# A change to a kernel

A Trainium2 kernel in Tile for eight cores. Each change is traced through the code before it is run; then its result is given, and at the end why.

## The inputs

From the reference program:

~~~python
kernel_name = 'mk_flamingo_gated_d2_seqx_r4_d7c4d1'
~~~

The reference program's inputs, by name, type and shape, before any split over the cores:

~~~text
x: bfloat16 [4, 1024, 256]
ctx_768: bfloat16 [4, 77, 192]
g_xattn: bfloat16 [2]
g_ffn: bfloat16 [2]
L0_xattn_Wq: bfloat16 [256, 256]
L0_xattn_bq: bfloat16 [256]
L0_xattn_Wk: bfloat16 [192, 256]
L0_xattn_bk: bfloat16 [256]
L0_xattn_Wv: bfloat16 [192, 256]
L0_xattn_bv: bfloat16 [256]
L0_ffn_gate_w: bfloat16 [8, 256]
L0_ffn_w1: bfloat16 [8, 512, 256]
L0_ffn_w2: bfloat16 [8, 256, 512]
L0_ffn_w3: bfloat16 [8, 512, 256]
L1_xattn_Wq: bfloat16 [256, 1024]
L1_xattn_Wk: bfloat16 [192, 1024]
L1_xattn_Wv: bfloat16 [192, 1024]
L1_xattn_Wo: bfloat16 [1024, 256]
L1_xattn_bo: bfloat16 [256]
L1_ffn_gate_w: bfloat16 [8, 256]
L1_ffn_w_gate: bfloat16 [8, 1024, 256]
L1_ffn_w_up: bfloat16 [8, 1024, 256]
L1_ffn_w_down: bfloat16 [8, 256, 1024]
~~~

## The kernel

This version passes the check below. Parts that the changes do not touch are left out, as marked.

~~~python
import numpy as np
from concourse import mybir
from concourse.kernels.custom_comms.operand import DstId, remote_transfer
from concourse.libnrt import PhysicalAddress, get_dma_mask_from_physical, logical_to_physical_core_id
BF = mybir.dt.bfloat16
F32 = mybir.dt.float32
ALU = mybir.AluOpType
ACTF = mybir.ActivationFunctionType
AX = mybir.AxisListType
GROUP = [list(range(8))]
P = 128
NT = 4
D = 256
LK = 77
HEADS = 16
LEVELS = 5
T = 32
EPS = 1e-5
def input_shard_spec():
    b = ("core_a", "core_b")
    return {
        "x": (b, "hbm", None),
        "ctx_768": (b, None, None),
        "L1_ffn_w_gate": ("hbm", None, None),
        "L1_ffn_w_up": ("hbm", None, None),
        "L1_ffn_w_down": ("hbm", None, None),
    }
def _route(arm, rank):
    lg = arm.logical
    src = logical_to_physical_core_id(lg, arm.node_id_4, trn_type="TRN2")
    dst = logical_to_physical_core_id(lg - lg % 8 + rank, arm.node_id_4, trn_type="TRN2")
    pa = PhysicalAddress.from_phys(dst)
    mask = get_dma_mask_from_physical(src, dst)
    return DstId(rid=pa.rid, pnc=pa.pnc), [e for e in range(16) if mask >> e & 1]
def _mask(engines):
    return sum(1 << e for e in engines)
def kernel(tc, ins, outs):
    nc = tc.nc
    V, A, G, PE = nc.vector, nc.scalar, nc.gpsimd, nc.tensor
    def full(k):
        t = ins[k]
        return t[tuple(slice(None) for _ in t.shape)]
# ... lines 43 to 50 left out
    ):
        def psA():
            return pa_pool.tile([P, 2, 512], F32, name="psa")
        def psB(dtype=F32):
            return pb_pool.tile([P, 512 if dtype == F32 else 1024], dtype, name="psb", tag="psb")
        xb = ap.tile([P, NT, D], BF, name="xb")
        nc.sync.dma_start(out=xb[:], in_=full("x").flatten_outer_dims().rearrange("(n p) d -> p n d", p=P))
        ctx = ap.tile([LK, 192], BF, name="ctx")
        A.dma_start(out=ctx[:], in_=full("ctx_768").flatten_outer_dims())
        def load_c(k, n, eng):
            t = wp.tile([P, 2, n], BF, name=k)
            eng.dma_start(out=t[:, 0, :], in_=ins[k][0:128, :])
            eng.dma_start(out=t[:64, 1, :], in_=ins[k][128:192, :])
            return t
        wk0 = load_c("L0_xattn_Wk", 256, A)
        bqk = cp.tile([P, 2, 2], BF, name="bqk")
# ... lines 67 to 69 left out
        wq0T = wp.tile([P, 2, D], BF, name="wq0T")
        nc.sync.dma_start_transpose(out=wq0T[:], in_=full("L0_xattn_Wq"))
        xT = ap.tile([P, 2, 512], BF, name="xT")
        nc.sync.dma_start_transpose(out=xT[:], in_=full("x").flatten_outer_dims())
        wv0 = load_c("L0_xattn_Wv", 256, A)
        bv = cp.tile([1, D], BF, name="bv")
        G.dma_start(out=bv[:], in_=full("L0_xattn_bv").unsqueeze(0))
        gin = cp.tile([P, 4], BF, name="gin")
        G.dma_start(out=gin[:, 0:2], in_=full("g_xattn").partition_broadcast(P))
        G.dma_start(out=gin[:, 2:4], in_=full("g_ffn").partition_broadcast(P))
        gws = cp.tile([8, 2, D], BF, name="gws")
        G.dma_start(out=gws[:, 0, :], in_=full("L0_ffn_gate_w"))
        G.dma_start(out=gws[:, 1, :], in_=full("L1_ffn_gate_w"))
        bo = cp.tile([1, D], BF, name="bo")
        G.dma_start(out=bo[:], in_=full("L1_xattn_bo").unsqueeze(0))
        def wbuf(shape, name):
            return bp.tile(shape, BF, name=name, tag="wbuf")
        w1T, w3T, w2T = [], [], []
        for e in range(8):
            if e % 2 == 0:
                a1 = wbuf([P, 2, 2, 512], f"w1T{e}")
                a3 = wbuf([P, 2, 2, 512], f"w3T{e}")
                a2 = wbuf([P, 2, 4, D], f"w2T{e}")
# ... lines 93 to 95 left out
            nc.sync.dma_start_transpose(out=w1T[e], in_=ins["L0_ffn_w1"][e])
            nc.sync.dma_start_transpose(out=w3T[e], in_=ins["L0_ffn_w3"][e])
            nc.sync.dma_start_transpose(out=w2T[e], in_=ins["L0_ffn_w2"][e])
        wk1 = load_c("L1_xattn_Wk", 1024, nc.sync)
        wv1 = load_c("L1_xattn_Wv", 1024, nc.sync)
        wq1T = wp.tile([P, 8, D], BF, name="wq1T")
        nc.sync.dma_start_transpose(out=wq1T[:], in_=full("L1_xattn_Wq"))
        wo1 = wp.tile([P, 8, D], BF, name="wo1")
        nc.sync.dma_start(out=wo1[:], in_=full("L1_xattn_Wo").rearrange("(t p) d -> p t d", p=P))
        wgT = [wbuf([P, 2, 1024], f"wgT{e}") for e in range(4)]
        wuT = [wbuf([P, 2, 1024], f"wuT{e}") for e in range(4)]
        wdT = [wbuf([P, 8, D], f"wdT{e}") for e in range(4)]
        for e in range(4):
# ... lines 109 to 111 left out
        identf = cp.tile([P, P], F32, name="identf")
        G.memset(identf[:], 0.0)
        G.affine_select(out=identf[:], in_=identf[:], compare_op=ALU.not_equal, fill=1.0,
                        base=0, pattern=[[-1, P]], channel_multiplier=1)
        ident = cp.tile([P, P], BF, name="ident")
        V.tensor_copy(out=ident[:], in_=identf[:])
        ones = cp.tile([P, P], BF, name="ones")
        V.memset(ones[:], 1.0)
        onesm = cp.tile([P, P], F32, name="onesm")
        V.memset(onesm[:], 1.0 / D)
        tri = cp.tile([P, P], BF, name="tri")
        G.affine_select(out=tri[:], in_=ones[:], compare_op=ALU.is_gt, fill=0.0,
                        base=0, pattern=[[1, P]], channel_multiplier=-1)
        iota256 = cp.tile([P, D], F32, name="iota256")
        G.iota(iota256[:], pattern=[[1, D]], base=0, channel_multiplier=0, allow_small_or_imprecise_dtypes=True)
        iob = cp.tile([P, D], BF, name="iob")
        V.tensor_copy(out=iob[:], in_=iota256[:])
        mhalf = cp.tile([P, NT], F32, name="mhalf")
        V.memset(mhalf[:], -0.5)
        tg = cp.tile([P, 4], F32, name="tg")
        A.activation(out=tg[:], in_=gin[:], func=ACTF.Tanh)
        def rstd_of(mv):
            ve = kp.tile([P, NT], F32, name="ve")
            G.tensor_scalar(out=ve[:], in0=mv[:, :, 1], scalar1=EPS, scalar2=None, op0=ALU.add)
            rs = kp.tile([P, NT], F32, name="rstd")
            G.tensor_tensor(out=rs[:], in0=ve[:], in1=mhalf[:], op=ALU.pow)
            return rs
        def stats(src):
            st = kp.tile([P, NT, 6], F32, name="bnst")
            mv = kp.tile([P, NT, 2], F32, name="bnmv")
            for i in range(NT):
                V.bn_stats(out=st[:, i, :], in_=src[:, i, :])
                V.bn_aggr(out=mv[:, i, :], in_=st[:, i, :])
            return mv, rstd_of(mv)
        ctxT = ap.tile([P, 2, LK], BF, name="ctxT")
        pt = psB(BF)
        PE.transpose(out=pt[:, 0:LK], in_=ctx[:, 0:128], identity=ident[:LK, :LK])
        PE.transpose(out=pt[:64, 128:128 + LK], in_=ctx[:, 128:192], identity=ident[:LK, :LK])
        V.tensor_copy(out=ctxT[:, 0, :], in_=pt[:, 0:LK])
        V.tensor_copy(out=ctxT[:64, 1, :], in_=pt[:64, 128:128 + LK])
        CK = ((0, 128), (1, 64))
# ... lines 153 to 157 left out
        kf = ap.tile([P, 2, LK], F32, name="kf")
        khl = ap.tile([P, 2, 2, LK], BF, name="khl")
# ... lines 160 to 162 left out
        V.tensor_copy(out=khl[:, 0], in_=kf[:])
        V.tensor_tensor(out=khl[:, 1], in0=kf[:], in1=khl[:, 0], op=ALU.subtract)
        bqr = ap.tile([P, 2, P], BF, name="bqr")
# ... lines 166 to 173 left out
        bbc = ap.tile([P, LK], F32, name="bbc")
        V.tensor_copy(out=bbc[:], in_=pb[:, 0:LK])
# ... lines 176 to 183 left out
        Af = ap.tile([P, 2, LK], F32, name="Af")
        V.tensor_copy(out=Af[:], in_=pA[:, 0:256].rearrange("p (t k) -> p t k", t=2)[:, :, 0:LK])
# ... lines 186 to 188 left out
        Ac = ap.tile([P, 2, LK], F32, name="Ac")
        V.tensor_tensor(out=Ac[:], in0=Af[:], in1=pm[:, 0:LK].unsqueeze(1).to_broadcast([P, 2, LK]), op=ALU.subtract)
        Ahl = ap.tile([P, 2, 2, LK], BF, name="Ahl")
        V.tensor_copy(out=Ahl[:, 0], in_=Ac[:])
        V.tensor_tensor(out=Ahl[:, 1], in0=Ac[:], in1=Ahl[:, 0], op=ALU.subtract)
# ... lines 194 to 197 left out
        vf = ap.tile([LK, D], F32, name="vf")
        A.copy(out=vf[:], in_=pv[:LK, 0:D])
        _, rstd0 = stats(xb)
        pS = psB()
        for i in range(NT):
            n = 0
# ... lines 204 to 208 left out
        lg = ap.tile([P, NT, LK], F32, name="lg")
# ... lines 210 to 212 left out
        nmx = kp.tile([P, NT], F32, name="nmx")
        V.tensor_reduce(out=nmx[:], in_=lg[:], axis=AX.X, op=ALU.max, negate=True)
        ex = ap.tile([P, NT, LK], F32, name="ex")
        sm = kp.tile([P, NT], F32, name="sm")
        for i in range(NT):
            A.activation(out=ex[:, i, :], in_=lg[:, i, :], func=ACTF.Exp, bias=nmx[:, i:i + 1], accum_out=sm[:, i:i + 1])
        rs = kp.tile([P, NT], F32, name="rs")
        V.reciprocal(out=rs[:], in_=sm[:])
        V.tensor_scalar(out=rs[:], in0=rs[:], scalar1=tg[:, 0:1], scalar2=None, op0=ALU.mult)
        pe_ = psB()
        for i in range(NT):
            PE.transpose(out=pe_[:LK, i * 128:(i + 1) * 128], in_=ex[:, i, :], identity=identf[:])
        eT = ap.tile([LK, 512], F32, name="eT")
        V.tensor_copy(out=eT[:], in_=pe_[:LK, :])
        acc = ap.tile([P, NT, D], F32, name="acc")
        for j in range(2):
            po = psB()
            for i in (2 * j, 2 * j + 1):
                o = po[:, (i % 2) * D:(i % 2 + 1) * D]
                PE.matmul(o, lhsT=eT[:, i * 128:(i + 1) * 128], rhs=vf[:], start=True, stop=True)
                V.scalar_tensor_tensor(out=acc[:, i, :], in0=o, scalar=rs[:, i:i + 1], in1=xb[:, i, :],
                                       op0=ALU.mult, op1=ALU.add)
        gwT = cp.tile([P, 2, 2, 8], F32, name="gwT")
        pt = psB(BF)
        for l in range(2):
            for dt in range(2):
                PE.transpose(out=pt[:, (l * 2 + dt) * 8:(l * 2 + dt + 1) * 8], in_=gws[:, l, dt * 128:(dt + 1) * 128],
                             identity=ident[:8, :8])
        V.tensor_copy(out=gwT[:].rearrange("p l t e -> p (l t e)"), in_=pt[:, 0:32])
        def normalize(mv, rstd, src, dst, dst_b=None):
            for i in range(NT):
                V.tensor_scalar(out=dst[:, i, :], in0=src[:, i, :], scalar1=mv[:, i, 0:1], scalar2=rstd[:, i:i + 1],
                                op0=ALU.subtract, op1=ALU.mult)
                if dst_b is not None:
                    A.copy(out=dst_b[:, i, :], in_=dst[:, i, :])
        def transpose_f32(src, dst_b, dst_f):
            for i in range(NT):
                p = psB()
                for dt in range(2):
                    PE.transpose(out=p[:, dt * 128:(dt + 1) * 128], in_=src[:, i, dt * 128:(dt + 1) * 128],
                                 identity=identf[:])
                pr = p[:, 0:256].rearrange("p (t k) -> p t k", t=2)
                if dst_b is not None:
                    A.copy(out=dst_b[:, :, i * 128:(i + 1) * 128], in_=pr)
                if dst_f is not None:
                    V.tensor_copy(out=dst_f[:, :, i * 128:(i + 1) * 128], in_=pr)
        def gate_logits(xnTf, l):
            p = psB()
            for i in range(NT):
                for dt in range(2):
                    PE.matmul(p[:, i * 8:(i + 1) * 8], lhsT=xnTf[:, dt, i * 128:(i + 1) * 128], rhs=gwT[:, l, dt, :],
                              start=dt == 0, stop=dt == 1)
            return p
        xn = ap.tile([P, NT, D], F32, name="xn", tag="f4", bufs=3)
        xnTf = ap.tile([P, 2, 512], F32, name="xnTf", tag="f4", bufs=3)
        xnT = ap.tile([P, 2, 512], BF, name="xnT")
# ... lines 269 to 272 left out
        gl = ap.tile([P, NT, 8], F32, name="gl")
        V.tensor_copy(out=gl[:].rearrange("p n e -> p (n e)"), in_=pg[:, 0:32])
        m8 = ap.tile([P, NT, 8], F32, name="m8")
        i8 = ap.tile([P, NT, 8], mybir.dt.uint32, name="i8")
# ... lines 277 to 279 left out
        i8f = ap.tile([P, NT, 2], F32, name="i8f")
        V.tensor_copy(out=i8f[:], in_=i8[:, :, 0:2])
        d12 = kp.tile([P, NT], F32, name="d12")
        V.tensor_tensor(out=d12[:], in0=m8[:, :, 1], in1=m8[:, :, 0], op=ALU.subtract)
        e12 = kp.tile([P, NT], F32, name="e12")
        A.activation(out=e12[:], in_=d12[:], func=ACTF.Exp)
        den = kp.tile([P, NT], F32, name="den")
        V.tensor_scalar(out=den[:], in0=e12[:], scalar1=1.0, scalar2=None, op0=ALU.add)
        wt = ap.tile([P, 2, NT], F32, name="wt")
        V.reciprocal(out=wt[:, 0, :], in_=den[:])
        V.tensor_scalar(out=wt[:, 0, :], in0=wt[:, 0, :], scalar1=tg[:, 2:3], scalar2=None, op0=ALU.mult)
        V.tensor_tensor(out=wt[:, 1, :], in0=wt[:, 0, :], in1=e12[:], op=ALU.mult)
        io8 = iota256[:, 0:8].unsqueeze(1).to_broadcast([P, NT, 8])
        wg = ap.tile([P, NT, 8], F32, name="wg")
        oh = [kp.tile([P, NT, 8], F32, name=f"oh{k}") for k in range(2)]
# ... lines 295 to 297 left out
        V.tensor_tensor(out=wg[:], in0=oh[0][:], in1=oh[1][:], op=ALU.add)
        for e in range(8):
            h = kp.tile([P, 4, 512], BF, name="h0", tag="t4", bufs=4)
            for f in range(4):
# ... lines 302 to 308 left out
                s = kp.tile([P, 512], BF, name="s0")
                A.activation(out=s[:], in_=pp[:, 0, :], func=ACTF.Silu)
                V.tensor_tensor(out=h[:, f, :], in0=pp[:, 1, :], in1=s[:], op=ALU.mult)
            for j in range(2):
                po = psB()
                for i in (2 * j, 2 * j + 1):
                    o = po[:, (i % 2) * D:(i % 2 + 1) * D]
                    for f in range(4):
                        PE.matmul(o, lhsT=h[:, f, i * 128:(i + 1) * 128], rhs=w2T[e][:, f, :], start=f == 0, stop=f == 3)
                    V.scalar_tensor_tensor(out=acc[:, i, :], in0=o, scalar=wg[:, i, e:e + 1], in1=acc[:, i, :],
                                           op0=ALU.mult, op1=ALU.add)
        kT1 = ap.tile([P, 8, LK], BF, name="kT1")
        vT1 = ap.tile([P, 8, LK], BF, name="vT1")
        for wsrc, dst in ((wk1, kT1), (wv1, vT1)):
            for q in range(2):
                p = psB()
                for t in range(4):
                    it = q * 4 + t
                    for c, n in CK:
                        PE.matmul(p[:, t * 128:t * 128 + LK], lhsT=wsrc[:n, c, it * 128:(it + 1) * 128], rhs=ctxT[:n, c, :],
                                  start=c == 0, stop=c == 1)
                A.copy(out=dst[:, q * 4:(q + 1) * 4, :], in_=p[:].rearrange("p (t k) -> p t k", t=4)[:, :, 0:LK])
        A1 = ap.tile([P, 2, HEADS, LK], BF, name="A1")
        for dt in range(2):
            for q in range(4):
                for par in range(2):
                    p = psB()
                    for t in range(2):
                        hh = q * 4 + t * 2 + par
                        lo = par * 64
                        PE.matmul(p[:, t * 128:t * 128 + LK], lhsT=wq1T[lo:lo + 64, hh // 2, dt * 128:(dt + 1) * 128],
                                  rhs=kT1[lo:lo + 64, hh // 2, :], start=True, stop=True)
                    A.mul(out=A1[:, dt, :, :].rearrange("p (q t r) k -> p q r t k", q=4, t=2)[:, q, par],
                          in_=p[:, 0:256].rearrange("p (t k) -> p t k", t=2)[:, :, 0:LK], mul=0.125)
        vo_d = nc.dram_tensor("vo_scratch", [HEADS, LK, D], BF)
        vo77 = [wbuf([LK, 8, D], f"vo77{u}") for u in range(2)]
        for q in range(4):
            for par in range(2):
                p = psB()
                for t in range(2):
                    hh = q * 4 + t * 2 + par
                    lo = par * 64
                    PE.matmul(p[:LK, t * D:(t + 1) * D], lhsT=vT1[lo:lo + 64, hh // 2, :], rhs=wo1[lo:lo + 64, hh // 2, :],
                              start=True, stop=True)
                A.copy(out=vo77[q // 2][:].rearrange("k (q t r) d -> k q r t d", q=2, t=2)[:, q % 2, par],
                       in_=p[:LK, :].rearrange("p (t d) -> p t d", t=2))
        for u in range(2):
            A.dma_start(out=vo_d[u * 8:(u + 1) * 8, :, :].rearrange("h k d -> k h d"), in_=vo77[u][:])
        JT = 10
        JL = HEADS * LK - 9 * 128
        vo = ap.tile([P, JT, D], BF, name="vo")
        vflat = vo_d[:, :, :].rearrange("h k d -> (h k) d")
        A.dma_start(out=vo[:, 0:9, :], in_=vflat[0:1152, :].rearrange("(t p) d -> p t d", p=P))
        A.dma_start(out=vo[:JL, 9, :], in_=vflat[1152:1232, :])
        mv, rstd = stats(acc)
        xn2 = ap.tile([P, NT, D], BF, name="xn2")
        normalize(mv, rstd, acc, xn2)
        xn2T = ap.tile([P, 2, 512], BF, name="xn2T")
# ... lines 367 to 372 left out
        for i in range(NT):
            at = kp.tile([P, HEADS, LK], BF, name="at")
            for u in range(2):
# ... lines 376 to 382 left out
                mx = kp.tile([P, 8], F32, name="mx")
                V.tensor_reduce(out=mx[:].rearrange("p (b h) -> p b h", b=2), in_=sv, axis=AX.X, op=ALU.max)
                df = kp.tile([P, 8, LK], F32, name="df")
# ... lines 386 to 388 left out
                ee = kp.tile([P, 8, LK], BF, name="ee")
                A.activation(out=ee[:], in_=df[:], func=ACTF.Exp)
                s1 = kp.tile([P, 8], F32, name="s1")
# ... lines 392 to 396 left out
            aT = kp.tile([P, JT, P], BF, name="aT")
# ... lines 398 to 417 left out
        xn3 = ap.tile([P, NT, D], F32, name="xn3", tag="f4", bufs=3)
        xn3b = ap.tile([P, NT, D], BF, name="xn3b")
        normalize(mv, rstd, acc, xn3, xn3b)
        xn3T = ap.tile([P, 2, 512], F32, name="xn3T", tag="f4", bufs=3)
# ... lines 422 to 424 left out
        mx = kp.tile([P, NT], F32, name="mx1")
        V.tensor_reduce(out=mx[:], in_=pgv, axis=AX.X, op=ALU.max)
        ge = ap.tile([P, NT, 8], F32, name="ge")
        V.tensor_tensor(out=ge[:], in0=pgv, in1=mx[:].unsqueeze(2).to_broadcast([P, NT, 8]), op=ALU.subtract)
        A.activation(out=ge[:], in_=ge[:], func=ACTF.Exp)
        sm = kp.tile([P, NT], F32, name="sm1")
        V.tensor_reduce(out=sm[:], in_=ge[:], axis=AX.X, op=ALU.add)
        V.reciprocal(out=sm[:], in_=sm[:])
        aff = ap.tile([P, 2, NT, 4], F32, name="aff")
        V.tensor_tensor(out=aff[:], in0=ge[:].rearrange("p n (g e) -> p g n e", g=2),
                        in1=sm[:].unsqueeze(1).unsqueeze(3).to_broadcast([P, 2, NT, 4]), op=ALU.mult)
        xg = ap.tile([P, 2, NT, D], BF, name="xg")
        ag = ap.tile([P, 2, NT, 4], F32, name="ag")
        ysum = ap.tile([P, 2, NT, D], BF, name="ysum")
        every = [wbuf([P, 2, NT, D], f"every{k}") for k in range(4)]
        for t in every:
            G.memset(t[:].rearrange("p r n d -> p (r n d)").bitcast(F32), 0.0)
        cc_cm = tc.collective(replica_groups=GROUP, shared_outs=[xg[:], ag[:], ysum[:]] + [t[:] for t in every], sems=4)
        cc = cc_cm.__enter__()
        for arm in tc.SwitchCoreId([mybir.EngineType.Pool], n=512):
            r = arm.logical % 8
            tr = []
            for q in (0, 1):
                dst, en = _route(arm, (r & 6) | q)
                mine = en[q * 8:q * 8 + 8]
                tr.append(remote_transfer(dst_ids=[dst], dma_engine_mask=_mask(mine), remote_sem=cc.sems[0].sem,
                                          src=aff[:, q], dst=ag[:, r & 1]))
            cc.remote_dma_fused(tr)
            tr = []
            for q in (0, 1):
                dst, en = _route(arm, (r & 6) | q)
                mine = en[q * 8:q * 8 + 8]
                tr.append(remote_transfer(dst_ids=[dst], dma_engine_mask=_mask(mine), remote_sem=cc.sems[1].sem,
                                          src=xn3b[:], dst=xg[:, r & 1]))
            cc.remote_dma_fused(tr)
        cc.wait_inc(cc.sems[0], 16, acquire=[ag[:]])
        cc.wait_inc(cc.sems[1], 16, acquire=[xg[:]])
        a = ag[:].rearrange("p g n e -> p (g n) e")
        step = 1.0 / T
        thr = ap.tile([P, 4, T], F32, name="thr")
        iot = iota256[:, 0:T].unsqueeze(1).to_broadcast([P, 4, T])
        V.tensor_scalar(out=thr[:], in0=iot, scalar1=step, scalar2=None, op0=ALU.mult)
        lo = ap.tile([P, 4], F32, name="lo")
        V.memset(lo[:], 0.0)
        for lv in range(LEVELS):
            mk = kp.tile([P, 8, 4, T], BF, name="mk")
            for t in range(8):
                V.tensor_tensor(out=mk[:, t], in0=a[:, t, :].unsqueeze(2).to_broadcast([P, 4, T]), in1=thr[:], op=ALU.is_ge)
            pc = psB()
            for t in range(8):
                PE.matmul(pc[:, 0:4 * T], lhsT=ones[:], rhs=mk[:, t].rearrange("p e t -> p (e t)"), start=t == 0, stop=t == 7)
            gk = kp.tile([P, 4, T], F32, name="gk")
            V.tensor_scalar(out=gk[:].rearrange("p e t -> p (e t)"), in0=pc[:, 0:4 * T], scalar1=255.5, scalar2=step,
                            op0=ALU.is_ge, op1=ALU.mult)
            nn = kp.tile([P, 4], F32, name="nn")
            V.tensor_reduce(out=nn[:], in_=gk[:], axis=AX.X, op=ALU.add)
            V.scalar_tensor_tensor(out=lo[:], in0=nn[:], scalar=-step, in1=lo[:], op0=ALU.add, op1=ALU.add)
            if lv < LEVELS - 1:
                step = step / T
                V.scalar_tensor_tensor(out=thr[:], in0=iot, scalar=step, in1=lo[:].unsqueeze(2).to_broadcast([P, 4, T]),
                                       op0=ALU.mult, op1=ALU.add)
        hi = kp.tile([P, 4], F32, name="hi")
        V.tensor_scalar(out=hi[:], in0=lo[:], scalar1=step, scalar2=None, op0=ALU.add)
        m2 = ap.tile([P, 8, 2, 4], BF, name="m2")
        V.tensor_tensor(out=m2[:, :, 0, :], in0=a, in1=hi[:].unsqueeze(1).to_broadcast([P, 8, 4]), op=ALU.is_ge)
        ge_lo = kp.tile([P, 8, 4], BF, name="ge_lo")
        V.tensor_tensor(out=ge_lo[:], in0=a, in1=lo[:].unsqueeze(1).to_broadcast([P, 8, 4]), op=ALU.is_ge)
        V.tensor_tensor(out=m2[:, :, 1, :], in0=ge_lo[:], in1=m2[:, :, 0, :], op=ALU.subtract)
        m2f = m2[:].rearrange("p t k e -> p (t k e)")
        pp_ = psB()
        PE.matmul(pp_[:, 0:64], lhsT=tri[:], rhs=m2f, start=True, stop=False)
        for s in range(1, 8):
            PE.matmul(pp_[:, s * 8:64], lhsT=ones[:], rhs=m2f[:, 0:64 - s * 8], start=False, stop=s == 7)
        pn = psB()
        for t in range(8):
            PE.matmul(pn[:, 0:8], lhsT=ones[:], rhs=m2f[:, t * 8:(t + 1) * 8], start=t == 0, stop=t == 7)
        cgt = kp.tile([P, 4], F32, name="cgt")
        V.tensor_copy(out=cgt[:], in_=pn[:, 0:4])
        ppv = pp_[:, 0:64].rearrange("p (t k e) -> p t k e", t=8, k=2)
        pe1 = kp.tile([P, 8, 4], F32, name="pe1")
        V.tensor_tensor(out=pe1[:], in0=ppv[:, :, 1, :], in1=cgt[:].unsqueeze(1).to_broadcast([P, 8, 4]), op=ALU.add)
        V.tensor_tensor(out=pe1[:], in0=pe1[:], in1=m2[:, :, 1, :], op=ALU.mult)
        pg1 = kp.tile([P, 8, 4], F32, name="pg1")
        V.tensor_tensor(out=pg1[:], in0=ppv[:, :, 0, :], in1=m2[:, :, 0, :], op=ALU.mult)
        V.tensor_tensor(out=pe1[:], in0=pe1[:], in1=pg1[:], op=ALU.add)
        un = kp.tile([P, 8, 4], F32, name="un")
        V.tensor_scalar(out=un[:], in0=ge_lo[:], scalar1=-4096.0, scalar2=4096.0, op0=ALU.mult, op1=ALU.add)
        pos = ap.tile([P, 8, 4], F32, name="pos")
        V.tensor_tensor(out=pos[:], in0=pe1[:], in1=un[:], op=ALU.add)
        ab = ap.tile([P, 8, 4], BF, name="ab")
        V.tensor_copy(out=ab[:], in_=a)
        xgt = xg[:].rearrange("p g n d -> p (g n) d")
        PT = [wbuf([P, 2, 8, P], f"PT{e}") for e in range(4)]
        xe = ap.tile([P, 4, 2, D], BF, name="xe")
        for e in range(4):
            Pm = kp.tile([P, 8, D], BF, name="Pm", tag="t4", bufs=4)
# ... lines 521 to 523 left out
            for dt in range(2):
                for t in range(8):
                    PE.matmul(px[:, dt * D:(dt + 1) * D], lhsT=xgt[:, t, dt * 128:(dt + 1) * 128], rhs=Pm[:, t, :],
                              start=t == 0, stop=t == 7)
            xi = kp.tile([P, 2, D], BF, name="xi")
# ... lines 529 to 534 left out
            gsl = kp.tile([P, 2], F32, name="gsl")
# ... lines 536 to 542 left out
            h = kp.tile([P, 8, D], BF, name="h1", tag="t4", bufs=4)
            for ip in range(4):
# ... lines 545 to 551 left out
                s_ = kp.tile([P, 512], BF, name="s1t")
# ... lines 553 to 556 left out
            for rh in range(2):
                for i in range(8):
                    PE.matmul(pd[:, rh * D:(rh + 1) * D], lhsT=h[:, i, rh * 128:(rh + 1) * 128], rhs=wdT[e][:, i, :],
                              start=i == 0, stop=i == 7)
                V.tensor_scalar(out=xe[:, e, rh, :], in0=pd[:, rh * D:(rh + 1) * D], scalar1=gsl[:, rh:rh + 1], scalar2=None,
                                op0=ALU.mult)
        yt = ap.tile([P, 8, D], BF, name="yt", tag="f4", bufs=3)
        for t in range(8):
            py = psB()
            n = 0
            for e in range(4):
                for rh in range(2):
                    PE.matmul(py[:, 0:D], lhsT=PT[e][:, rh, t, :], rhs=xe[:, e, rh, :], start=n == 0, stop=n == 7)
                    n += 1
            A.copy(out=yt[:, t, :], in_=py[:, 0:D])
        for arm in tc.SwitchCoreId([mybir.EngineType.Pool], n=512):
            r = arm.logical % 8
            tr = []
            for q in (0, 1):
                dst, en = _route(arm, (r & 6) | q)
                mine = en[q * 8:q * 8 + 8]
                tr.append(remote_transfer(dst_ids=[dst], dma_engine_mask=_mask(mine), remote_sem=cc.sems[2].sem,
                                          src=yt[:, q * 4:(q + 1) * 4, :], dst=ysum[:, r & 1]))
            cc.remote_dma_fused(tr)
        cc.wait_inc(cc.sems[2], 16, acquire=[ysum[:]])
        fin = ap.tile([P, NT, D], BF, name="fin")
        for i in range(NT):
            yy = kp.tile([P, D], BF, name="yy")
            V.tensor_tensor(out=yy[:], in0=ysum[:, 0, i, :], in1=ysum[:, 1, i, :], op=ALU.add)
            V.scalar_tensor_tensor(out=fin[:, i, :], in0=yy[:], scalar=tg[:, 3:4], in1=acc[:, i, :], op0=ALU.mult, op1=ALU.add)
        for arm in tc.SwitchCoreId([mybir.EngineType.Pool], n=512):
            r = arm.logical % 8
            dst, en = _route(arm, 0)
            cc.remote_dma_fused([remote_transfer(dst_ids=[dst], dma_engine_mask=_mask(en[:8]), remote_sem=cc.sems[3].sem,
                                                 src=fin[:], dst=every[r // 2][:, r % 2])])
            if r == 0:
                cc.wait_inc(cc.sems[3], 64, acquire=[t[:] for t in every])
        cc_cm.__exit__(None, None, None)
        of = outs[0][:, :, :].flatten_outer_dims().rearrange("(r n p) d -> p r n d", p=P, n=NT)
        for r in range(8):
            nc.sync.dma_start(out=of[:, r], in_=every[r // 2][:, r % 2])
~~~

## The check

Each version is built for the chip and then run in the instruction-level simulator with its race detector on. The run must end, and the outputs must be finite and agree with the reference within bounds. A version can fail by a data race, a semaphore race, a deadlock, NaN or inf, wrong values, a read of memory that it has not written, or a refusal by the build. The simulator fills memory that was never written with NaN and refuses most reads of bytes that still belong to an earlier tile. Tile gives a tile its slot at its first write; tiles of one tag take their slots in the order in which the code first writes them, while other ready work may be reordered; a deadlock over slots is found when the kernel is built.

## Change 1, to the kernel above

~~~diff
--- before.py
+++ after.py
@@ -84,6 +84,12 @@
         G.dma_start(out=bo[:], in_=full("L1_xattn_bo").unsqueeze(0))
         def wbuf(shape, name):
             return bp.tile(shape, BF, name=name, tag="wbuf")
+        wk1 = load_c("L1_xattn_Wk", 1024, nc.sync)
+        wv1 = load_c("L1_xattn_Wv", 1024, nc.sync)
+        wq1T = wp.tile([P, 8, D], BF, name="wq1T")
+        nc.sync.dma_start_transpose(out=wq1T[:], in_=full("L1_xattn_Wq"))
+        wo1 = wp.tile([P, 8, D], BF, name="wo1")
+        nc.sync.dma_start(out=wo1[:], in_=full("L1_xattn_Wo").rearrange("(t p) d -> p t d", p=P))
         w1T, w3T, w2T = [], [], []
         for e in range(8):
             if e % 2 == 0:
@@ -96,12 +102,6 @@
             nc.sync.dma_start_transpose(out=w1T[e], in_=ins["L0_ffn_w1"][e])
             nc.sync.dma_start_transpose(out=w3T[e], in_=ins["L0_ffn_w3"][e])
             nc.sync.dma_start_transpose(out=w2T[e], in_=ins["L0_ffn_w2"][e])
-        wk1 = load_c("L1_xattn_Wk", 1024, nc.sync)
-        wv1 = load_c("L1_xattn_Wv", 1024, nc.sync)
-        wq1T = wp.tile([P, 8, D], BF, name="wq1T")
-        nc.sync.dma_start_transpose(out=wq1T[:], in_=full("L1_xattn_Wq"))
-        wo1 = wp.tile([P, 8, D], BF, name="wo1")
-        nc.sync.dma_start(out=wo1[:], in_=full("L1_xattn_Wo").rearrange("(t p) d -> p t d", p=P))
         wgT = [wbuf([P, 2, 1024], f"wgT{e}") for e in range(4)]
         wuT = [wbuf([P, 2, 1024], f"wuT{e}") for e in range(4)]
         wdT = [wbuf([P, 8, D], f"wdT{e}") for e in range(4)]
@@ -126,6 +126,23 @@
         G.iota(iota256[:], pattern=[[1, D]], base=0, channel_multiplier=0, allow_small_or_imprecise_dtypes=True)
         iob = cp.tile([P, D], BF, name="iob")
         V.tensor_copy(out=iob[:], in_=iota256[:])
+        jcol = cp.tile([P, 1], F32, name="jcol")
+        pcol = cp.tile([P, 1], F32, name="pcol")
+        G.iota(pcol[:], pattern=[[0, 1]], base=0, channel_multiplier=1, allow_small_or_imprecise_dtypes=True)
+        sel4 = cp.tile([P, 4], F32, name="sel4")
+        G.memset(sel4[:], 0.0)
+        G.affine_select(out=sel4[:], in_=sel4[:], compare_op=ALU.not_equal, fill=1.0,
+                        base=0, pattern=[[-T, 4]], channel_multiplier=1)
+        blk = cp.tile([P, P], BF, name="blk")
+        G.memset(blk[:], 0.0)
+        jg = cp.tile([P, 1], F32, name="jg")
+        V.memset(jg[:], 0.0)
+        for g in range(4):
+            V.memset(blk[g * T:(g + 1) * T, g * T:(g + 1) * T], 1.0)
+            V.memset(jg[g * T:(g + 1) * T, :], float(g * T))
+        V.tensor_tensor(out=jcol[:], in0=pcol[:], in1=jg[:], op=ALU.subtract)
+        onef = cp.tile([P, P], F32, name="onef")
+        V.memset(onef[:], 1.0)
         mhalf = cp.tile([P, NT], F32, name="mhalf")
         V.memset(mhalf[:], -0.5)
         tg = cp.tile([P, 4], F32, name="tg")
@@ -197,6 +214,13 @@
         PE.matmul(pv[:LK, 0:D], lhsT=ones[0:1, 0:LK], rhs=bv[0:1, :], start=False, stop=True)
         vf = ap.tile([LK, D], F32, name="vf")
         A.copy(out=vf[:], in_=pv[:LK, 0:D])
+        gwT = cp.tile([P, 2, 2, 8], F32, name="gwT")
+        pt = psB(BF)
+        for l in range(2):
+            for dt in range(2):
+                PE.transpose(out=pt[:, (l * 2 + dt) * 8:(l * 2 + dt + 1) * 8], in_=gws[:, l, dt * 128:(dt + 1) * 128],
+                             identity=ident[:8, :8])
+        V.tensor_copy(out=gwT[:].rearrange("p l t e -> p (l t e)"), in_=pt[:, 0:32])
         _, rstd0 = stats(xb)
         pS = psB()
         for i in range(NT):
@@ -216,6 +240,17 @@
         sm = kp.tile([P, NT], F32, name="sm")
         for i in range(NT):
             A.activation(out=ex[:, i, :], in_=lg[:, i, :], func=ACTF.Exp, bias=nmx[:, i:i + 1], accum_out=sm[:, i:i + 1])
+        kT1 = ap.tile([P, 8, LK], BF, name="kT1")
+        vT1 = ap.tile([P, 8, LK], BF, name="vT1")
+        for wsrc, dst in ((wk1, kT1), (wv1, vT1)):
+            for q in range(2):
+                p = psB()
+                for t in range(4):
+                    it = q * 4 + t
+                    for c, n in CK:
+                        PE.matmul(p[:, t * 128:t * 128 + LK], lhsT=wsrc[:n, c, it * 128:(it + 1) * 128], rhs=ctxT[:n, c, :],
+                                  start=c == 0, stop=c == 1)
+                A.copy(out=dst[:, q * 4:(q + 1) * 4, :], in_=p[:].rearrange("p (t k) -> p t k", t=4)[:, :, 0:LK])
         rs = kp.tile([P, NT], F32, name="rs")
         V.reciprocal(out=rs[:], in_=sm[:])
         V.tensor_scalar(out=rs[:], in0=rs[:], scalar1=tg[:, 0:1], scalar2=None, op0=ALU.mult)
@@ -232,13 +267,6 @@
                 PE.matmul(o, lhsT=eT[:, i * 128:(i + 1) * 128], rhs=vf[:], start=True, stop=True)
                 V.scalar_tensor_tensor(out=acc[:, i, :], in0=o, scalar=rs[:, i:i + 1], in1=xb[:, i, :],
                                        op0=ALU.mult, op1=ALU.add)
-        gwT = cp.tile([P, 2, 2, 8], F32, name="gwT")
-        pt = psB(BF)
-        for l in range(2):
-            for dt in range(2):
-                PE.transpose(out=pt[:, (l * 2 + dt) * 8:(l * 2 + dt + 1) * 8], in_=gws[:, l, dt * 128:(dt + 1) * 128],
-                             identity=ident[:8, :8])
-        V.tensor_copy(out=gwT[:].rearrange("p l t e -> p (l t e)"), in_=pt[:, 0:32])
         def normalize(mv, rstd, src, dst, dst_b=None):
             for i in range(NT):
                 V.tensor_scalar(out=dst[:, i, :], in0=src[:, i, :], scalar1=mv[:, i, 0:1], scalar2=rstd[:, i:i + 1],
@@ -263,6 +291,38 @@
                     PE.matmul(p[:, i * 8:(i + 1) * 8], lhsT=xnTf[:, dt, i * 128:(i + 1) * 128], rhs=gwT[:, l, dt, :],
                               start=dt == 0, stop=dt == 1)
             return p
+        A1 = ap.tile([P, 2, HEADS, LK], BF, name="A1")
+        for dt in range(2):
+            for q in range(4):
+                for par in range(2):
+                    p = psB()
+                    for t in range(2):
+                        hh = q * 4 + t * 2 + par
+                        lo = par * 64
+                        PE.matmul(p[:, t * 128:t * 128 + LK], lhsT=wq1T[lo:lo + 64, hh // 2, dt * 128:(dt + 1) * 128],
+                                  rhs=kT1[lo:lo + 64, hh // 2, :], start=True, stop=True)
+                    A.mul(out=A1[:, dt, :, :].rearrange("p (q t r) k -> p q r t k", q=4, t=2)[:, q, par],
+                          in_=p[:, 0:256].rearrange("p (t k) -> p t k", t=2)[:, :, 0:LK], mul=0.125)
+        vo_d = nc.dram_tensor("vo_scratch", [HEADS, LK, D], BF)
+        vo77 = [kp.tile([LK, 8, D], BF, name=f"vo77{u}", tag="t4", bufs=4) for u in range(2)]
+        for q in range(4):
+            for par in range(2):
+                p = psB()
+                for t in range(2):
+                    hh = q * 4 + t * 2 + par
+                    lo = par * 64
+                    PE.matmul(p[:LK, t * D:(t + 1) * D], lhsT=vT1[lo:lo + 64, hh // 2, :], rhs=wo1[lo:lo + 64, hh // 2, :],
+                              start=True, stop=True)
+                A.copy(out=vo77[q // 2][:].rearrange("k (q t r) d -> k q r t d", q=2, t=2)[:, q % 2, par],
+                       in_=p[:LK, :].rearrange("p (t d) -> p t d", t=2))
+        for u in range(2):
+            A.dma_start(out=vo_d[u * 8:(u + 1) * 8, :, :].rearrange("h k d -> k h d"), in_=vo77[u][:])
+        JT = 10
+        JL = HEADS * LK - 9 * 128
+        vo = ap.tile([P, JT, D], BF, name="vo")
+        vflat = vo_d[:, :, :].rearrange("h k d -> (h k) d")
+        A.dma_start(out=vo[:, 0:9, :], in_=vflat[0:1152, :].rearrange("(t p) d -> p t d", p=P))
+        A.dma_start(out=vo[:JL, 9, :], in_=vflat[1152:1232, :])
         xn = ap.tile([P, NT, D], F32, name="xn", tag="f4", bufs=3)
         xnTf = ap.tile([P, 2, 512], F32, name="xnTf", tag="f4", bufs=3)
         xnT = ap.tile([P, 2, 512], BF, name="xnT")
@@ -317,49 +377,6 @@
                         PE.matmul(o, lhsT=h[:, f, i * 128:(i + 1) * 128], rhs=w2T[e][:, f, :], start=f == 0, stop=f == 3)
                     V.scalar_tensor_tensor(out=acc[:, i, :], in0=o, scalar=wg[:, i, e:e + 1], in1=acc[:, i, :],
                                            op0=ALU.mult, op1=ALU.add)
-        kT1 = ap.tile([P, 8, LK], BF, name="kT1")
-        vT1 = ap.tile([P, 8, LK], BF, name="vT1")
-        for wsrc, dst in ((wk1, kT1), (wv1, vT1)):
-            for q in range(2):
-                p = psB()
-                for t in range(4):
-                    it = q * 4 + t
-                    for c, n in CK:
-                        PE.matmul(p[:, t * 128:t * 128 + LK], lhsT=wsrc[:n, c, it * 128:(it + 1) * 128], rhs=ctxT[:n, c, :],
-                                  start=c == 0, stop=c == 1)
-                A.copy(out=dst[:, q * 4:(q + 1) * 4, :], in_=p[:].rearrange("p (t k) -> p t k", t=4)[:, :, 0:LK])
-        A1 = ap.tile([P, 2, HEADS, LK], BF, name="A1")
-        for dt in range(2):
-            for q in range(4):
-                for par in range(2):
-                    p = psB()
-                    for t in range(2):
-                        hh = q * 4 + t * 2 + par
-                        lo = par * 64
-                        PE.matmul(p[:, t * 128:t * 128 + LK], lhsT=wq1T[lo:lo + 64, hh // 2, dt * 128:(dt + 1) * 128],
-                                  rhs=kT1[lo:lo + 64, hh // 2, :], start=True, stop=True)
-                    A.mul(out=A1[:, dt, :, :].rearrange("p (q t r) k -> p q r t k", q=4, t=2)[:, q, par],
-                          in_=p[:, 0:256].rearrange("p (t k) -> p t k", t=2)[:, :, 0:LK], mul=0.125)
-        vo_d = nc.dram_tensor("vo_scratch", [HEADS, LK, D], BF)
-        vo77 = [wbuf([LK, 8, D], f"vo77{u}") for u in range(2)]
-        for q in range(4):
-            for par in range(2):
-                p = psB()
-                for t in range(2):
-                    hh = q * 4 + t * 2 + par
-                    lo = par * 64
-                    PE.matmul(p[:LK, t * D:(t + 1) * D], lhsT=vT1[lo:lo + 64, hh // 2, :], rhs=wo1[lo:lo + 64, hh // 2, :],
-                              start=True, stop=True)
-                A.copy(out=vo77[q // 2][:].rearrange("k (q t r) d -> k q r t d", q=2, t=2)[:, q % 2, par],
-                       in_=p[:LK, :].rearrange("p (t d) -> p t d", t=2))
-        for u in range(2):
-            A.dma_start(out=vo_d[u * 8:(u + 1) * 8, :, :].rearrange("h k d -> k h d"), in_=vo77[u][:])
-        JT = 10
-        JL = HEADS * LK - 9 * 128
-        vo = ap.tile([P, JT, D], BF, name="vo")
-        vflat = vo_d[:, :, :].rearrange("h k d -> (h k) d")
-        A.dma_start(out=vo[:, 0:9, :], in_=vflat[0:1152, :].rearrange("(t p) d -> p t d", p=P))
-        A.dma_start(out=vo[:JL, 9, :], in_=vflat[1152:1232, :])
         mv, rstd = stats(acc)
         xn2 = ap.tile([P, NT, D], BF, name="xn2")
         normalize(mv, rstd, acc, xn2)
@@ -433,68 +450,94 @@
         aff = ap.tile([P, 2, NT, 4], F32, name="aff")
         V.tensor_tensor(out=aff[:], in0=ge[:].rearrange("p n (g e) -> p g n e", g=2),
                         in1=sm[:].unsqueeze(1).unsqueeze(3).to_broadcast([P, 2, NT, 4]), op=ALU.mult)
-        xg = ap.tile([P, 2, NT, D], BF, name="xg")
-        ag = ap.tile([P, 2, NT, 4], F32, name="ag")
-        ysum = ap.tile([P, 2, NT, D], BF, name="ysum")
         every = [wbuf([P, 2, NT, D], f"every{k}") for k in range(4)]
         for t in every:
             G.memset(t[:].rearrange("p r n d -> p (r n d)").bitcast(F32), 0.0)
-        cc_cm = tc.collective(replica_groups=GROUP, shared_outs=[xg[:], ag[:], ysum[:]] + [t[:] for t in every], sems=4)
+        xgp = ap.tile([P, NT, D], BF, name="xgp")
+        agp = ap.tile([P, NT, 4], F32, name="agp")
+        ysum = ap.tile([P, NT, D], BF, name="ysum")
+        par = cp.tile([P, 2], F32, name="par")
+        cc_cm = tc.collective(replica_groups=GROUP, shared_outs=[xgp[:], agp[:], ysum[:]] + [t[:] for t in every], sems=6)
         cc = cc_cm.__enter__()
         for arm in tc.SwitchCoreId([mybir.EngineType.Pool], n=512):
             r = arm.logical % 8
-            tr = []
-            for q in (0, 1):
-                dst, en = _route(arm, (r & 6) | q)
-                mine = en[q * 8:q * 8 + 8]
-                tr.append(remote_transfer(dst_ids=[dst], dma_engine_mask=_mask(mine), remote_sem=cc.sems[0].sem,
-                                          src=aff[:, q], dst=ag[:, r & 1]))
-            cc.remote_dma_fused(tr)
-            tr = []
-            for q in (0, 1):
-                dst, en = _route(arm, (r & 6) | q)
-                mine = en[q * 8:q * 8 + 8]
-                tr.append(remote_transfer(dst_ids=[dst], dma_engine_mask=_mask(mine), remote_sem=cc.sems[1].sem,
-                                          src=xn3b[:], dst=xg[:, r & 1]))
-            cc.remote_dma_fused(tr)
-        cc.wait_inc(cc.sems[0], 16, acquire=[ag[:]])
-        cc.wait_inc(cc.sems[1], 16, acquire=[xg[:]])
-        a = ag[:].rearrange("p g n e -> p (g n) e")
+            dst, en = _route(arm, r ^ 1)
+            cc.remote_dma_fused([remote_transfer(dst_ids=[dst], dma_engine_mask=_mask(en), remote_sem=cc.sems[0].sem,
+                                                 src=aff[:, 1 - (r & 1)], dst=agp[:])])
+            cc.remote_dma_fused([remote_transfer(dst_ids=[dst], dma_engine_mask=_mask(en), remote_sem=cc.sems[1].sem,
+                                                 src=xn3b[:], dst=xgp[:])])
+            G.memset(par[:, 0:1], float(r & 1))
+            G.memset(par[:, 1:2], float(1 - (r & 1)))
+        a = ap.tile([P, 8, 4], F32, name="a")
+        own = kp.tile([P, NT, 4], F32, name="own")
+        V.tensor_scalar(out=own[:], in0=aff[:, 0], scalar1=par[:, 1:2], scalar2=None, op0=ALU.mult)
+        V.scalar_tensor_tensor(out=a[:, 0:4, :], in0=aff[:, 1], scalar=par[:, 0:1], in1=own[:], op0=ALU.mult, op1=ALU.add)
+        qm = ap.tile([P, 2, P], BF, name="qm")
+        for k in range(2):
+            V.tensor_scalar(out=qm[:, k, :], in0=ones[:], scalar1=par[:, k:k + 1], scalar2=None, op0=ALU.mult)
+        cc.wait_inc(cc.sems[0], 16, acquire=[agp[:]])
+        V.tensor_copy(out=a[:, 4:8, :], in_=agp[:])
+        ar = ap.tile([P, 8, P], F32, name="ar", tag="f4", bufs=3)
+        prow = psA()
+        arep = ap.tile([P, 8, 4, T], F32, name="arep", tag="f4", bufs=3)
+        for g, eng in ((0, A.copy), (1, V.tensor_copy)):
+            eng(out=arep[:, 4 * g:4 * g + 4], in_=a[:, 4 * g:4 * g + 4, :].unsqueeze(3).to_broadcast([P, 4, 4, T]))
+        for t in range(8):
+            PE.matmul(prow[:, t // 4, (t % 4) * 128:(t % 4 + 1) * 128],
+                      lhsT=arep[:, t].rearrange("p e j -> p (e j)"), rhs=identf[:], start=True, stop=True)
+            if t % 4 == 3:
+                eng = A.copy if t == 3 else V.tensor_copy
+                eng(out=ar[:, t - 3:t + 1, :].rearrange("p t k -> p (t k)"), in_=prow[:, t // 4, :])
+        arf = ar[:].rearrange("p t k -> p (t k)")
         step = 1.0 / T
-        thr = ap.tile([P, 4, T], F32, name="thr")
-        iot = iota256[:, 0:T].unsqueeze(1).to_broadcast([P, 4, T])
-        V.tensor_scalar(out=thr[:], in0=iot, scalar1=step, scalar2=None, op0=ALU.mult)
-        lo = ap.tile([P, 4], F32, name="lo")
-        V.memset(lo[:], 0.0)
+        thr = kp.tile([P, 1], F32, name="thr")
+        V.tensor_scalar(out=thr[:], in0=jcol[:], scalar1=step, scalar2=None, op0=ALU.mult)
+        lo1 = kp.tile([P, 1], F32, name="lo1")
+        V.memset(lo1[:], 0.0)
+        junk = kp.tile([P, 1024], BF, name="junk", tag="t4", bufs=4)
         for lv in range(LEVELS):
-            mk = kp.tile([P, 8, 4, T], BF, name="mk")
-            for t in range(8):
-                V.tensor_tensor(out=mk[:, t], in0=a[:, t, :].unsqueeze(2).to_broadcast([P, 4, T]), in1=thr[:], op=ALU.is_ge)
+            cnt = kp.tile([P, 1], F32, name="cnt")
+            V.tensor_scalar(out=junk[:], in0=arf, scalar1=thr[:], scalar2=None, op0=ALU.is_ge, op1=ALU.add, accum_out=cnt[:])
+            gk = kp.tile([P, 1], BF, name="gk")
+            V.tensor_scalar(out=gk[:], in0=cnt[:], scalar1=255.5, scalar2=step, op0=ALU.is_ge, op1=ALU.mult)
             pc = psB()
-            for t in range(8):
-                PE.matmul(pc[:, 0:4 * T], lhsT=ones[:], rhs=mk[:, t].rearrange("p e t -> p (e t)"), start=t == 0, stop=t == 7)
-            gk = kp.tile([P, 4, T], F32, name="gk")
-            V.tensor_scalar(out=gk[:].rearrange("p e t -> p (e t)"), in0=pc[:, 0:4 * T], scalar1=255.5, scalar2=step,
-                            op0=ALU.is_ge, op1=ALU.mult)
-            nn = kp.tile([P, 4], F32, name="nn")
-            V.tensor_reduce(out=nn[:], in_=gk[:], axis=AX.X, op=ALU.add)
-            V.scalar_tensor_tensor(out=lo[:], in0=nn[:], scalar=-step, in1=lo[:], op0=ALU.add, op1=ALU.add)
+            PE.matmul(pc[:, 0:1], lhsT=blk[:], rhs=gk[:], start=True, stop=True)
+            base = kp.tile([P, 1], F32, name="base")
+            V.tensor_scalar(out=base[:], in0=lo1[:], scalar1=-step, scalar2=None, op0=ALU.add)
+            lo2 = kp.tile([P, 1], F32, name="lo2")
+            if lv < LEVELS - 1:
+                nb = kp.tile([P, 1], F32, name="nb")
+                V.scalar_tensor_tensor(out=nb[:], in0=jcol[:], scalar=step / T, in1=base[:], op0=ALU.mult, op1=ALU.add)
+                thr = kp.tile([P, 1], F32, name="thr")
+                V.tensor_tensor(out=thr[:], in0=pc[:, 0:1], in1=nb[:], op=ALU.add)
+            V.tensor_tensor(out=lo2[:], in0=pc[:, 0:1], in1=base[:], op=ALU.add)
+            lo1 = lo2
             if lv < LEVELS - 1:
                 step = step / T
-                V.scalar_tensor_tensor(out=thr[:], in0=iot, scalar=step, in1=lo[:].unsqueeze(2).to_broadcast([P, 4, T]),
-                                       op0=ALU.mult, op1=ALU.add)
-        hi = kp.tile([P, 4], F32, name="hi")
-        V.tensor_scalar(out=hi[:], in0=lo[:], scalar1=step, scalar2=None, op0=ALU.add)
+        lsel = kp.tile([P, 2, 4], F32, name="lsel")
+        V.tensor_scalar(out=lsel[:, 0, :], in0=sel4[:], scalar1=lo1[:], scalar2=None, op0=ALU.mult)
+        V.scalar_tensor_tensor(out=lsel[:, 1, :], in0=sel4[:], scalar=step, in1=lsel[:, 0, :], op0=ALU.mult, op1=ALU.add)
+        plo = psB()
+        PE.matmul(plo[:, 0:8], lhsT=onef[:], rhs=lsel[:].rearrange("p k e -> p (k e)"), start=True, stop=True)
+        lohi = kp.tile([P, 2, 4], F32, name="lohi")
+        V.tensor_copy(out=lohi[:].rearrange("p k e -> p (k e)"), in_=plo[:, 0:8])
+        lo, hi = lohi[:, 0, :], lohi[:, 1, :]
         m2 = ap.tile([P, 8, 2, 4], BF, name="m2")
-        V.tensor_tensor(out=m2[:, :, 0, :], in0=a, in1=hi[:].unsqueeze(1).to_broadcast([P, 8, 4]), op=ALU.is_ge)
+        V.tensor_tensor(out=m2[:, :, 0, :], in0=a[:], in1=hi.unsqueeze(1).to_broadcast([P, 8, 4]), op=ALU.is_ge)
         ge_lo = kp.tile([P, 8, 4], BF, name="ge_lo")
-        V.tensor_tensor(out=ge_lo[:], in0=a, in1=lo[:].unsqueeze(1).to_broadcast([P, 8, 4]), op=ALU.is_ge)
+        V.tensor_tensor(out=ge_lo[:], in0=a[:], in1=lo.unsqueeze(1).to_broadcast([P, 8, 4]), op=ALU.is_ge)
         V.tensor_tensor(out=m2[:, :, 1, :], in0=ge_lo[:], in1=m2[:, :, 0, :], op=ALU.subtract)
         m2f = m2[:].rearrange("p t k e -> p (t k e)")
         pp_ = psB()
         PE.matmul(pp_[:, 0:64], lhsT=tri[:], rhs=m2f, start=True, stop=False)
-        for s in range(1, 8):
-            PE.matmul(pp_[:, s * 8:64], lhsT=ones[:], rhs=m2f[:, 0:64 - s * 8], start=False, stop=s == 7)
+        for s in range(1, 4):
+            for g in (0, 32):
+                PE.matmul(pp_[:, g + s * 8:g + 32], lhsT=ones[:], rhs=m2f[:, g:g + 32 - s * 8], start=False, stop=False)
+        for s in range(4):
+            for k, g in enumerate((0, 32)):
+                PE.matmul(pp_[:, g:g + 32].rearrange("p (t c) -> p t c", t=4), lhsT=qm[:, k, :],
+                          rhs=m2[:, 4 - 4 * k + s].rearrange("p k e -> p (k e)").unsqueeze(1).to_broadcast([P, 4, 8]),
+                          start=False, stop=s == 3 and k == 1)
         pn = psB()
         for t in range(8):
             PE.matmul(pn[:, 0:8], lhsT=ones[:], rhs=m2f[:, t * 8:(t + 1) * 8], start=t == 0, stop=t == 7)
@@ -512,8 +555,8 @@
         pos = ap.tile([P, 8, 4], F32, name="pos")
         V.tensor_tensor(out=pos[:], in0=pe1[:], in1=un[:], op=ALU.add)
         ab = ap.tile([P, 8, 4], BF, name="ab")
-        V.tensor_copy(out=ab[:], in_=a)
-        xgt = xg[:].rearrange("p g n d -> p (g n) d")
+        V.tensor_copy(out=ab[:], in_=a[:])
+        cc.wait_inc(cc.sems[1], 16, acquire=[xgp[:]])
         PT = [wbuf([P, 2, 8, P], f"PT{e}") for e in range(4)]
         xe = ap.tile([P, 4, 2, D], BF, name="xe")
         for e in range(4):
@@ -523,7 +566,7 @@
             px = psB()
             for dt in range(2):
                 for t in range(8):
-                    PE.matmul(px[:, dt * D:(dt + 1) * D], lhsT=xgt[:, t, dt * 128:(dt + 1) * 128], rhs=Pm[:, t, :],
+                    PE.matmul(px[:, dt * D:(dt + 1) * D], lhsT=(xn3b if t < 4 else xgp)[:, t % 4, dt * 128:(dt + 1) * 128], rhs=Pm[:, t, :],
                               start=t == 0, stop=t == 7)
             xi = kp.tile([P, 2, D], BF, name="xi")
             V.tensor_copy(out=xi[:].rearrange("p t r -> p (t r)"), in_=px[:])
@@ -560,38 +603,45 @@
                               start=i == 0, stop=i == 7)
                 V.tensor_scalar(out=xe[:, e, rh, :], in0=pd[:, rh * D:(rh + 1) * D], scalar1=gsl[:, rh:rh + 1], scalar2=None,
                                 op0=ALU.mult)
-        yt = ap.tile([P, 8, D], BF, name="yt", tag="f4", bufs=3)
-        for t in range(8):
+        def scatter(t):
             py = psB()
             n = 0
             for e in range(4):
                 for rh in range(2):
                     PE.matmul(py[:, 0:D], lhsT=PT[e][:, rh, t, :], rhs=xe[:, e, rh, :], start=n == 0, stop=n == 7)
                     n += 1
-            A.copy(out=yt[:, t, :], in_=py[:, 0:D])
-        for arm in tc.SwitchCoreId([mybir.EngineType.Pool], n=512):
-            r = arm.logical % 8
-            tr = []
-            for q in (0, 1):
-                dst, en = _route(arm, (r & 6) | q)
-                mine = en[q * 8:q * 8 + 8]
-                tr.append(remote_transfer(dst_ids=[dst], dma_engine_mask=_mask(mine), remote_sem=cc.sems[2].sem,
-                                          src=yt[:, q * 4:(q + 1) * 4, :], dst=ysum[:, r & 1]))
-            cc.remote_dma_fused(tr)
-        cc.wait_inc(cc.sems[2], 16, acquire=[ysum[:]])
+            return py
+        yt = ap.tile([P, NT, D], BF, name="yt")
         fin = ap.tile([P, NT, D], BF, name="fin")
-        for i in range(NT):
-            yy = kp.tile([P, D], BF, name="yy")
-            V.tensor_tensor(out=yy[:], in0=ysum[:, 0, i, :], in1=ysum[:, 1, i, :], op=ALU.add)
-            V.scalar_tensor_tensor(out=fin[:, i, :], in0=yy[:], scalar=tg[:, 3:4], in1=acc[:, i, :], op0=ALU.mult, op1=ALU.add)
-        for arm in tc.SwitchCoreId([mybir.EngineType.Pool], n=512):
-            r = arm.logical % 8
-            dst, en = _route(arm, 0)
-            cc.remote_dma_fused([remote_transfer(dst_ids=[dst], dma_engine_mask=_mask(en[:8]), remote_sem=cc.sems[3].sem,
-                                                 src=fin[:], dst=every[r // 2][:, r % 2])])
-            if r == 0:
-                cc.wait_inc(cc.sems[3], 64, acquire=[t[:] for t in every])
+        for n in range(NT):
+            py = scatter(4 + n)
+            A.copy(out=yt[:, n, :], in_=py[:, 0:D])
+            if n % 2 == 1:
+                for arm in tc.SwitchCoreId([mybir.EngineType.Pool], n=512):
+                    r = arm.logical % 8
+                    dst, en = _route(arm, r ^ 1)
+                    cc.remote_dma_fused([remote_transfer(dst_ids=[dst], dma_engine_mask=_mask(en),
+                                                         remote_sem=cc.sems[2 + n // 2].sem,
+                                                         src=yt[:, n - 1:n + 1, :], dst=ysum[:, n - 1:n + 1, :])])
+        for n in range(NT):
+            py = scatter(n)
+            V.scalar_tensor_tensor(out=acc[:, n, :], in0=py[:, 0:D], scalar=tg[:, 3:4], in1=acc[:, n, :],
+                                   op0=ALU.mult, op1=ALU.add)
+            if n % 2 == 1:
+                hs = slice(n - 1, n + 1)
+                cc.wait_inc(cc.sems[2 + n // 2], 16, acquire=[ysum[:, hs, :]])
+                V.scalar_tensor_tensor(out=fin[:, hs, :], in0=ysum[:, hs, :], scalar=tg[:, 3:4], in1=acc[:, hs, :],
+                                       op0=ALU.mult, op1=ALU.add)
+                for arm in tc.SwitchCoreId([mybir.EngineType.Pool], n=512):
+                    r = arm.logical % 8
+                    dst, en = _route(arm, 0)
+                    cc.remote_dma_fused([remote_transfer(dst_ids=[dst], dma_engine_mask=_mask(en[:8]),
+                                                         remote_sem=cc.sems[4 + n // 2].sem,
+                                                         src=fin[:, hs, :], dst=every[r // 2][:, r % 2, hs, :])])
+                    if r == 0:
+                        cc.wait_inc(cc.sems[4 + n // 2], 64, acquire=[t[:, :, hs, :] for t in every])
         cc_cm.__exit__(None, None, None)
         of = outs[0][:, :, :].flatten_outer_dims().rearrange("(r n p) d -> p r n d", p=P, n=NT)
-        for r in range(8):
-            nc.sync.dma_start(out=of[:, r], in_=every[r // 2][:, r % 2])
+        for h in range(2):
+            for r in range(8):
+                (nc.sync if r % 2 else A).dma_start(out=of[:, r, 2 * h:2 * h + 2], in_=every[r // 2][:, r % 2, 2 * h:2 * h + 2])
~~~

### Trace

1. The diff in order.
 - The `wk1`, `wv1`, `wq1T` and `wo1` loads move ahead of the expert loads on the sync queue.
 - New constants: `jcol`, `pcol`, `sel4`, `blk`, `jg`, `onef`.
 - `gwT` moves before `stats(xb)`, and `kT1`/`vT1` move after the `ex` loop.
 - `A1`, `vo77` and `vo` move before `xn`. `vo77` leaves tag `wbuf` for `t4`, 4 slots.
 - The exchange buffers become `xgp`, `agp` and a half-size `ysum`. `sems` goes from 4 to 6. `par` is written per arm.
 - The search runs on a replicated, transposed `ar`, with `arep` and `ar` in tag `f4` and `junk` in `t4`.
 - The rank matmuls into `pp_` use `qm`.
 - `xgt` is replaced by `xn3b`/`xgp`.
 - `yt`, `ysum`, `fin` and the output go by halves.

2. Moved names. Does each reader still follow its writer? `kT1` needs `wk1`, now loaded earlier, and `ctxT`, written well before. `A1` reads `wq1T` and `kT1`; `vo77` reads `vT1` and `wo1`; all are written above. `gwT` needs `gws` and `ident`, both earlier. The moved loops rebind `p`, `q`, `t`, `n`, `lo` and `par`, but `par = cp.tile(...)` and the later `lo` are bound after them. `rs` still reads `sm` from the `ex` loop. Nothing is stale.

3. Tag `t4`. `vo77` is [77, 8, 256] bf16, 4096 B, the same as `h0` at [P,4,512]. First-write order is `vo770`, `vo771`, eight `h0`, `junk` (2048 B), then `Pm`/`h1`. Could an `h0` wait for ever? `h0` 2 takes the slot of `vo770`, released when its DMA to `vo_d` ends, and that DMA needs only `A.copy` work ahead of it. `junk` holds one slot until the fifth level. Closed.

4. Tag `f4`, 3 slots of 4096 B. The order of first writes is `xn`(0), `xnTf`(1), `xn3`(2), `xn3T`(0), `arep`(1), `ar`(2), although `ar` is declared first. `arep` is [8,4,32] fp32 = 4096 B; `ar` is [8,128] fp32 = 4096 B. `ar` needs `xn3` or `xn3T` free. The readers of `xn3` are the `xn3b` copy and the transposes, and the remote send takes `xn3b`, not `xn3`. No cycle.

5. Tag `wbuf` loses the two `vo77` tiles; the order of the rest is unchanged, so later requests compete with fewer holders. For space, `xg` and `ysum` lose 2048 B each and `mk` disappears; `yt` adds 2048 B, and `blk`, `onef`, `qm` and the scalars well under 2 KiB. Growth is not the concern.

6. Constants. `jg` is zeroed, then set to 0, 32, 64, 96 at start partitions 0, 32, 64, 96, so `jcol` = p mod 32. `blk` is zeroed by G before V sets four 32x32 blocks, an overlap that dependency tracking orders. `sel4` has p - 32e = 0 filled with 1, so sel4[32e, e] = 1.

7. Routing the affinities. Even core: `par` = (0, 1), so `a[:, 0:4]` = aff[:,1]*0 + aff[:,0]*1; it sends aff[:,1] to the odd core. Odd core: `par` = (1, 0), own is aff[:,1], sent is aff[:,0]. Each core gets its own four experts for both token halves. `par` is written in every arm before V reads it.

8. Counts of the first exchange. Formerly two senders of 8 engines each met 16. Now one sender uses all of `en`. Does `en` have 16? The old even-to-odd send used `en[8:16]` and, with the odd core's own 8, had to reach 16, so that route has 16. The odd-to-even route showed only `en[:8]`; its length is set by `get_dma_mask_from_physical`, whose body is not printed. Nothing printed makes it shorter for the mirrored pair on one chip. This remains the least covered number.

9. Transposed values. `PE.matmul(prow..., lhsT=arep[:, t], rhs=identf[:])` gives row (e, j), column k equal to a[k, t, e]. t = 0..3 fill bank 0 at columns 0, 128, 256, 384; t = 4..7 fill bank 1; every column range is written once with `start=True`. The Trainium skill's PSUM page says `first_mm` clears bits and not data, so the earlier columns stay. Copies come after t = 3 and t = 7, by bank.

10. The search. Level 0: step 1/32, thr = j/32; `cnt` sums 1024 zero/one comparisons into fp32; `gk` is 0 or 2^-5, exact in bf16. `blk` sums 32 partitions: pc = n*step. `base` = -step, lo2 = (n-1)*step, and the next thr = j*step/32 + base + pc. That equals the old recurrence. Middle level 2 uses step 2^-15, last level 2^-25, all powers of two. Do new `thr` and `lo2` overwrite a value in use? The old `thr` is last read by `cnt`, the old `lo2` by `base`, both before the new writes. V reads one PSUM operand (`pc`) and one SBUF operand, which is legal.

11. `lsel` keeps partitions 0, 32, 64, 96, one expert each; `onef` sums to lo and hi on every partition. Zeros add nothing, and one nonzero term per column leaves no sum to round.

12. Ranks. `tri` opens 64 columns with `start=True`. Within a group, s = 1 adds m2f[g:g+24] to g+8..g+32, and s = 3 adds m2f[g:g+8] to g+24..g+32. Across groups, k = 0 adds tiles 4..7 to columns 0..31 times par0, so only on odd cores; k = 1 adds tiles 0..3 to columns 32..63 times par1, only on even cores. So the even half is counted first on both cores, as before. The shapes are [P,4,8] on both sides.

13. Token features: t < 4 reads `xn3b`, else `xgp` after the wait on `sems[1]`. The order matches `a`.

14. Return trip. `scatter(4+n)` holds partner tokens; each half sends 16 increments on `sems[2]` or `sems[3]`, one wait of 16 each, and the halves of `yt` and `ysum` are disjoint. `acc` takes tg*own and `fin` adds tg*ysum, the same sum as before. V reads `py` from PSUM and `acc` from SBUF.

15. Gather: 8 cores x 8 engines = 64 on `sems[4]`, then on `sems[5]`; only core 0 waits. Could core 0's first wait starve core 1? Core 1 needs both `yt` halves from core 0, and their sends stand before this loop. Core 0's second send follows its first wait, which needs only first-half sends. No circle. `every` is zeroed on all cores before the collective, and the 16 output DMAs cover both halves of every rank.

16. No fault follows from the printed lines. The riskiest new access is the partner's write into `agp`, read by `V.tensor_copy(out=a[:, 4:8, :], in_=agp[:])`; `cc.wait_inc(cc.sems[0], 16, acquire=[agp[:]])` closes it if the full mask carries 16 engines. The forecast is a pass, with that mask as the remaining doubt.

Verdict before the run: it passes the check (chance of passing: 80 in 100).

### Result

The version passed the check.

## Why change 1 passed

A near version deadlocked:

~~~text
concourse.bass_interp.DeadlockException: Deadlock detected!
Tile psb_505 (needed by I-506, InstMatmult from kernel.py::314) is waiting for a slot of tag 'psb' (without tag= or offset=, a tile's tag is its name) of pool 'psB' (bufs=4); all of that tag's slots are held by psb_489, psb_493, psb_497, psb_501.
Tile wdT1_197 (needed by I-205, InstDmaTransposeAnt from kernel.py::111) is waiting for a slot of tag 'wbuf' of pool 'big' (bufs=17); all of that tag's slots are held by w1T0_152, w1T2_161, w1T4_170, w1T6_179, w2T0_154, w2T2_163, w2T4_172, w2T6_181, w3T0_153, w3T2_162, w3T4_171, w3T6_180, wdT0_196, wgT0_188, wgT1_189, wuT0_192, wuT1_193.
[cut]
~~~

From that version to this one:

~~~diff
--- before.py
+++ after.py
@@ -305,5 +305,5 @@
                           in_=p[:, 0:256].rearrange("p (t k) -> p t k", t=2)[:, :, 0:LK], mul=0.125)
         vo_d = nc.dram_tensor("vo_scratch", [HEADS, LK, D], BF)
-        vo77 = [wbuf([LK, 8, D], f"vo77{u}") for u in range(2)]
+        vo77 = [kp.tile([LK, 8, D], BF, name=f"vo77{u}", tag="t4", bufs=4) for u in range(2)]
         for q in range(4):
             for par in range(2):
~~~

The riskiest place was the early `vo77`. The change moves its matmuls ahead of the expert loop, and `name=f"vo77{u}", tag="t4", bufs=4` keeps it safe: `vo770` and `vo771` are the first two tiles of that tag and get slots at once.

The near version differs only in `wbuf(...)`. Tiles of one tag are first written in code order (settled rule), so `vo77` must queue after all twelve `wgT`, `wuT` and `wdT`. The message names 17 holders: twelve `w1T`/`w3T`/`w2T` tiles plus `wgT0`, `wuT0`, `wdT0`, `wgT1`, `wuT1`. `wdT1` waits, so seven tiles stand ahead of `vo770`.

The four `psb` holders are, by count, the products for `vo770` (q = 0, 1 times par = 0, 1). Their `A.copy` cannot write `vo770`. The fifth, `psb_505`, gets no slot; counting from the hunk header, line 314 is the `vT1`/`wo1` matmul. Expert matmuls, which would free `w1T0`, come later and need `psB` through the transposes of `xn` (`transpose_f32` takes `p = psB()`; its call for `xn` is on left-out lines). The cycle closes.

Before the change, `vo77` stood in `wbuf` too, but after the expert loop, whose matmuls had no need of it. The near version gives no program, so nothing reaches a chip; the pass is a simulator result.

The trace in hindsight. The forecast was right. Step 3 carries it: `t4` gives `vo770` and `vo771` slots ahead of every `h0`. Step 5 saw `vo77` leave `wbuf` but never asked what early use there would do, so the decisive cycle is missing.

Step 15 is false in "Core 0's second send follows its first wait": here `cc.wait_inc` without `block_collective=True` executes nothing and holds later accesses to its `acquire=` buffers, the first-half slices of `every`. The second send reads `fin`, not one of those slices, so it is not held.

Step 8 rested on an unprinted function for a 16-engine mask; the pass settles that doubt for the simulator. Step 4's readers of `xn3` rest partly on left-out lines. Other recounted numbers hold.

To carry over. When work is moved ahead of a loop that frees a tag's slots, check whether its output tile queues in that same tag behind tiles waiting for the loop, and whether its PSUM tiles then block the loop.
